# A change to a kernel

A Trainium2 kernel in raw Bass. Each change is traced through the code before it is run; then its result is given, and at the end why.

## The inputs

The reference program's inputs, by name, type and shape:

~~~text
L0_attn_x: float32 [1, 4096, 256]
L0_attn_W_attn: float32 [256, 768]
L0_attn_b_attn: float32 [768]
L0_attn_W_proj: float32 [256, 256]
L0_attn_b_proj: float32 [256]
L0_ffn_w1_w: float32 [1024, 256]
L0_ffn_w1_s: float32 [1024]
L0_ffn_w2_w: float32 [1024, 256]
L0_ffn_w2_s: float32 [1024]
L0_ffn_h1_w: float32 [1024, 1024]
L0_ffn_h1_s: float32 [1024]
L0_ffn_h2_w: float32 [1024, 1024]
L0_ffn_h2_s: float32 [1024]
L0_ffn_w3_w: float32 [256, 1024]
L0_ffn_w3_s: float32 [256]
~~~

## The kernel

This version passes the check below. Parts that the changes do not touch are left out, as marked.

~~~python
from contextlib import ExitStack
import concourse.bass as bass
from concourse import mybir
ALU = mybir.AluOpType
ACT = mybir.ActivationFunctionType
F32 = mybir.dt.float32
F32R = mybir.dt.float32r
I32 = mybir.dt.int32
BF16 = mybir.dt.bfloat16
U16 = mybir.dt.uint16
AX_X = mybir.AxisListType.X
P = 128
TB = 512
DMA = 16
EPS = 1e-5
# ... lines 16 to 22 stand in the diff
    sp.dma_start(shared.ident[:], dram["ident"]).then_inc(shared.const_loaded, DMA)
    sp.dma_start(shared.future[:], dram["future"]).then_inc(shared.const_loaded, DMA)
    rows = dram["alibi_k"].rearrange("r (n t) -> r n t", t=TB)
    for p in range(2):
        for j in range(4):
            sp.dma_start(shared.Ks[0:ALIBI, p, :, j], rows).then_inc(shared.const_loaded, DMA)
            sp.dma_start(shared.Ks[Q_ROWS:Q_ROWS + 2, p, :, j], rows[2:4]).then_inc(shared.const_loaded, DMA)
CONST_DMAS = 2 + 2 * 4 * 2
def project(nc, dram, T, C, H, shared):
    NT = T // TB
    KC = C // P
    MQK = 2 * C // P
    SUB = TB // P
# ... lines 36 to 42 stand in the diff
        def sem(name):
            return ctx.enter_context(nc.semaphore(name))
        xT = sb("xT", [P, 2, KC, TB], F32)
        w_qkv = sb("w_qkv", [P, KC, 3 * C], F32)
        b_qk = sb("b_qk", [P, MQK], F32)
        b_qk_scaled = sb("b_qk_scaled", [P, MQK], F32)
        b_v = sb("b_v", [P, C], F32)
        full = sb("full", [P, 2, TB], F32)
        rest = sb("rest", [P, 2, TB], F32)
        parts = sb("parts", [P, 4, 3, TB], BF16)
        v_ones = sb("v_ones", [P, 2, SUB, G, 4, 2, D], F32)
        qk_psum = ctx.enter_context(nc.psum_tensor("qk_psum", [P, MQK, TB], F32))
        v_psum = ctx.enter_context(nc.psum_tensor("v_psum", [P, SUB // 2, 2, C], F32))
        w_loaded = sem("w_loaded")
        x_loaded = [sem("x_loaded_0"), sem("x_loaded_1")]
        bias_ready = sem("bias_ready")
        ones_ready = sem("ones_ready")
# ... lines 60 to 67 left out
        waits_passed = sem("waits_passed")
        block = ctx.enter_context(nc.Block())
        @block.sync
        def _(sp):
# ... lines 72 to 74 left out
            for stored in (*parts_stored, *v_stored):
                sp.sem_inc(stored, 1)
            load_constants(sp, dram, shared, ALIBI + len(Q_PART) * D)
            part_dst = dram["parts"].rearrange("c (m p) (n t) -> n m p c t", p=P, t=TB)
            v_dst = dram["v_ones"].rearrange("g p (n s) e -> n g p s e", s=SUB)
            with sp.Fori(0, NT // 2) as i:
                for u in range(2):
                    for m in range(MQK):
                        sp.wait_ge(parts_ready, 2 * MQK * i + MQK * u + m + 3)
                        sp.sem_inc(waits_passed, 1)
                        sp.dma_start(part_dst[2 * i + u, m], parts[:, m]).then_inc(parts_stored[m], DMA)
                    sp.wait_ge(v_sb_ready, 2 * i + u + 2)
                    sp.sem_inc(waits_passed, 1)
                    for g in range(G):
# ... lines 89 to 93 left out
            for u in range(2):
                sp.wait_ge(v_stored[u], DMA * G * NT // 2 + 1)
        @block.tensor
        def _(pe):
            pe.sem_inc(v_ready, 2)
            pe.wait_ge(w_loaded, 3 * DMA)
            with pe.Fori(0, NT // 2) as i:
                for u in range(2):
                    pe.wait_ge(x_loaded[u], DMA * i + DMA)
                    for m in range(MQK):
                        pe.wait_ge(full_ready, 2 * MQK * i + MQK * u + m + 1)
                        for k in range(KC):
                            mm = nc.tensor.matmul(qk_psum[:, m, :], w_qkv[:, k, m * P:(m + 1) * P],
                                                  xT[:, u, k, :], start=k == 0, stop=k == KC - 1)
                        mm.then_inc(qk_ready, 1)
                    pe.wait_ge(v_sb_ready, 2 * i + u + 1)
                    for s in range(SUB):
                        for k in range(KC):
                            mm = nc.tensor.matmul(v_psum[:, s // 2, s % 2, :], xT[:, u, k, s * P:(s + 1) * P],
                                                  w_qkv[:, k, 2 * C:3 * C], start=k == 0, stop=k == KC - 1)
                    mm.then_inc(v_ready, 1)
        @block.scalar
        def _(act):
            act.sem_inc(full_ready, MQK)
# ... lines 118 to 131 left out
        def _(dve):
            dve.sem_inc(parts_ready, 2)
            dve.sem_inc(v_sb_ready, 1)
            nc.vector.memset(v_ones[:], 1.0).then_inc(ones_ready, 1)
# ... lines 136 to 139 left out
            dve.wait_ge(ones_ready, 1)
            with dve.Fori(0, NT // 2) as i:
                for u in range(2):
# ... lines 143 to 151 left out
                    dve.wait_ge(v_stored[u], DMA * G * i + 1)
                    for s in range(SUB):
                        add = nc.vector.tensor_add(
                            v_ones[:, u, s, :, :, 0, :].rearrange("p g j d -> p (g j) d"),
                            v_psum[:, s // 2, s % 2, :].rearrange("p (h d) -> p h d", d=D),
                            b_v[:].rearrange("p (h d) -> p h d", d=D))
                    add.then_inc(v_sb_ready, 1)
        @block.gpsimd
        def _(pool):
            x_src = dram["xT"].rearrange("(k p) (n t) -> n p k t", p=P, t=TB)
            with pool.Fori(0, NT // 2) as i:
                for u in range(2):
                    pool.wait_ge(v_ready, 2 * i + u + 1)
                    pool.sem_inc(waits_passed, 1)
                    pool.dma_start(xT[:, u], x_src[2 * i + u]).then_inc(x_loaded[u], DMA)
def plan(NT, SUB):
# ... lines 168 to 173 left out
    for p in range(2):
        for tb in range(NT):
            for c in range(chunks[tb]):
                for u in range(SUB):
                    blocks = min(8, SUB * tb + u + 1 - 8 * c)
                    heads = 4 if blocks <= 2 else 2 if blocks <= 4 else 1
                    for j in range(0, 4, heads):
                        if late and late[0][0] == len(ring):
                            ring.append(("turn", late.pop(0)[1]))
                        last = (c, u, j + heads) == (chunks[tb] - 1, SUB - 1, 4)
                        ring.append(("unit", (p, tb, u, j, heads, c, blocks, last)))
# ... lines 185 to 189 left out
    for n, (_, tb, s) in enumerate(steps):
# ... lines 191 to 195 left out
    for quarter in range(4 * len(steps)):
        start = r
        r = max([r] + [entries for at, entries in due if at <= quarter])
        ahead = [(work[entries] - max(done, work[start])) / (time_of[at] - time_of[quarter])
                 for at, entries in due if at > quarter]
# ... lines 201 to 207 left out
    assert ring_at[-1].stop == len(ring)
    return steps, first_step, chunks, ring, ring_at
def attention(nc, dram, T, C, H, F, shared):
    NT = T // TB
    NB = T // P
    SUB = TB // P
    D = C // H
    G = H // 4
    QK_ROWS = ALIBI + len(Q_PART) * D
    ROWS = QK_ROWS + 2
    steps, first_step, chunks, ring, ring_at = plan(NT, SUB)
    NSTEP, NTILE, NRING, NTB = len(steps), 4 * len(steps), len(ring), 2 * NT
    SLOTS = 3
    PSLOTS = 12
    LAG = 2
    assert NTILE % SLOTS == 0 and NTILE % PSLOTS == 0 and NRING % 2 == 0 and ROWS <= P
    with ExitStack() as ctx:
        def sb(name, shape, dt):
            return ctx.enter_context(nc.sbuf_tensor(name, shape, dt))
        def ps(name, shape, dt):
            return ctx.enter_context(nc.psum_tensor(name, shape, dt))
        def sem(name):
            return ctx.enter_context(nc.semaphore(name))
        Qs = sb("Qs", [P, NT, 4, TB], BF16)
        Vs = sb("Vs", [P, NB, 4, 2 * D], F32)
        probs = sb("probs", [P, PSLOTS, TB], F32)
        Ks, future, ident, seen_bits = shared.Ks, shared.future, shared.ident, shared.seen_bits
        chunk_max = sb("chunk_max", [P, NT, 4, SUB, chunks[-1]], F32)
        row_max = sb("row_max", [P, NT, 4, SUB], F32)
# ... lines 237 to 245 stand in the diff
        y_psum = ps("y_psum", [P, TB], F32)
        q_loaded = [sem(f"q_loaded_{c}") for c in range(NT)]
        k_loaded = [[sem(f"k_loaded_{p}_{c}") for c in range(NT)] for p in range(2)]
        v_loaded = [sem(f"v_loaded_{c}") for c in range(NT)]
        ring_ready = sem("ring_ready")
        ring_free = sem("ring_free")
        small_done = sem("small_done")
        neg_ready = sem("neg_ready")
        neg_rows_ready = sem("neg_rows_ready")
        max_loaded = sem("max_loaded")
        scores_ready = sem("scores_ready")
# ... lines 257 to 265 stand in the diff
        chunk_stored = sem("chunk_stored")
        waits_passed = sem("waits_passed")
        block = ctx.enter_context(nc.Block())
        def load_q(sp, g, c):
            sp.dma_start(Qs[0:ALIBI, c], dram["alibi_q"].rearrange("(g j) r (n t) -> g n r j t", j=4, t=TB)[g, c]
                         ).then_inc(q_loaded[c], DMA)
            for n, part in enumerate(Q_PART):
                src = dram["parts"][part].rearrange("(a g j d) (n t) -> a g n d j t", a=2, j=4, d=D, t=TB)
                sp.dma_start(Qs[ALIBI + n * D:ALIBI + (n + 1) * D, c], src[0, g, c]).then_inc(q_loaded[c], DMA)
        def load_k(sp, g, p, c):
            for n, part in enumerate(K_PART):
                src = dram["parts"][part].rearrange("(a g j d) (n t) -> a g n d j t", a=2, j=4, d=D, t=TB)
                sp.dma_start(Ks[ALIBI + n * D:ALIBI + (n + 1) * D, p, c], src[1, g, c]).then_inc(k_loaded[p][c], DMA)
        def load_v(sp, g, c):
            sp.dma_start(Vs[:, SUB * c:SUB * (c + 1)].rearrange("p s j e -> p s (j e)"),
                         dram["v_ones"][g, :, SUB * c:SUB * (c + 1), :]).then_inc(v_loaded[c], DMA)
        Q_DMAS, K_DMAS = 1 + len(Q_PART), len(K_PART)
        CHUNKS = dram["ffn_w"].shape[0] // (G // 2)
        quiet = [k for k in range(NTB) if k % NT >= 2][:CHUNKS]
        assert len(quiet) == CHUNKS and CHUNKS * (G // 2) == dram["ffn_w"].shape[0]
        @block.sync
        def _(sp):
# ... lines 288 to 302 left out
            with sp.Fori(0, G // 2 - 1) as i:
                next_q(i, 0, 2 * i + 1)
                next_v(i, 0, 2 * i + 1)
                for c in range(NT):
                    load_k(sp, 2 * i + 2, 0, c)
                next_q(i, 1, 2 * i + 2)
                next_v(i, 1, 2 * i + 2)
                for c in range(NT):
                    load_k(sp, 2 * i + 3, 1, c)
            next_q(G // 2 - 1, 0, G - 1)
            next_v(G // 2 - 1, 0, G - 1)
            sp.dma_start(shared.w_proj[:], dram["w_proj"].rearrange("(k p) n -> p k n", p=P)).then_inc(shared.early_loaded, DMA)
            for rows, name in ((shared.b_proj, "b_proj"), (shared.s5, "s5")):
                sp.dma_start(rows[:], dram[name].rearrange("p (a c) -> p a c", a=2)).then_inc(shared.early_loaded, DMA)
            sp.dma_start(shared.ident_f[:], dram["ident_f"]).then_inc(shared.early_loaded, DMA)
            sp.dma_start(shared.scales[:], dram["scales"]).then_inc(shared.early_loaded, DMA)
            sp.wait_ge(chunk_stored, DMA * dram["ffn_w"].shape[0])
# ... lines 320 to 326 stand in the diff
        def _(pe):
            pe.sem_inc(pv_done, PSLOTS // 4)
            pe.wait_ge(shared.const_loaded, CONST_DMAS * DMA)
            def ring_entry(i, r):
                kind, what = ring[r]
                pe.wait_ge(ring_free, NRING * i + r + 1)
                if kind == "turn":
                    pe.wait_ge(neg_ready, NTB * i + what + 1)
                    nc.tensor.transpose(max_psum[0:32, r % 2, 0:P // 2].bitcast(BF16),
                                        neg_parts[:, what % NT].rearrange("p c h u -> p (c h u)"), ident[:]
                                        ).then_inc(ring_ready, 1)
                    return
                if kind == "none":
                    nc.tensor.matmul(max_psum[:, r % 2, 0:P], ident[:], ident[:], start=True, stop=True
                                     ).then_inc(ring_ready, 1)
                    return
                p, tb, u, first, heads, c, blocks, _ = what
# ... lines 344 to 346 left out
                for h in range(heads):
                    q_block = Qs[0:QK_ROWS, tb, first + h, u * P:(u + 1) * P]
                    for b in range(0, blocks, SUB):
                        w = min(SUB, blocks - b) * P
                        diag = 8 * c + b + w // P == SUB * tb + u + 1
                        at = h * (8 // heads) * P + b * P
                        mm = nc.tensor.matmul(max_psum[:, r % 2, at:at + w], q_block,
                                              Ks[0:QK_ROWS, p, (8 * c + b) // SUB, first + h, 0:w],
                                              start=True, stop=not diag)
                        if diag:
                            mm = nc.tensor.matmul(max_psum[:, r % 2, at + w - P:at + w], ident[:], future[:],
                                                  start=False, stop=True)
                mm.then_inc(ring_ready, 1)
            def score_tile(i, n, j):
# ... lines 361 to 368 left out
                if diag:
                    mm = nc.tensor.matmul(out[:, 0:P], future[:], ident[:], start=False, stop=True)
                mm.then_inc(scores_ready, 1)
            def weigh(i, n):
                p, tb, s = steps[n]
                skip = max(0, s - SUB * tb) * P
                if s == 0:
                    pe.wait_ge(acc_copied, NTB * i + NT * p + tb + 1)
                if s == SUB * tb:
                    pe.wait_ge(v_loaded[tb], DMA * (2 * i + p + 1))
                pe.wait_ge(exp_done, NTILE * i + 4 * n + 4 + SLOTS)
                for j in range(4):
                    mm = nc.tensor.matmul(y_psum[32 * j:32 * j + 32, skip:TB], Vs[:, s, j, :],
                                          probs[:, (4 * n + j) % PSLOTS, 0:TB - skip],
                                          start=s == 0, stop=s == SUB * (tb + 1) - 1)
                mm.then_inc(pv_done, 1)
            with pe.Fori(0, G // 2) as i:
                for n in range(NSTEP):
                    p, tb, s = steps[n]
                    for j in range(4):
                        if s == 0 and j == 0:
                            if n == 0:
                                for r in ring_at[0]:
                                    ring_entry(i, r)
                            pe.wait_ge(max_loaded, 2 * DMA * (NTB * i + NT * p + tb + 1))
                        score_tile(i, n, j)
                        if j == 1 and n >= LAG:
                            weigh(i, n - LAG)
                        if n or j:
                            for r in ring_at[4 * n + j]:
                                ring_entry(i, r)
                for n in range(NSTEP - LAG, NSTEP):
                    weigh(i, n)
        @block.scalar
        def _(act):
            act.sem_inc(exp_done, SLOTS)
            act.sem_inc(acc_copied, 1)
# ... lines 406 to 420 stand in the diff
                    skip = max(0, s - SUB * tb) * P
                    act.wait_ge(pv_done, NSTEP * i + n + 1)
                    for j in range(4):
                        e = 4 * n + j
                        act.wait_ge(scores_ready, NTILE * i + e + 1)
                        nc.scalar.activation(probs[:, e % PSLOTS, 0:TB - skip], score_psum[:, e % SLOTS, 0:TB - skip],
                                             ACT.Exp).then_inc(exp_done, 1)
# ... lines 428 to 435 stand in the diff
        def _(dve):
            dve.sem_inc(ring_free, 2)
            def reduce_entry(i, r):
                kind, what = ring[r]
                dve.wait_ge(ring_ready, NRING * i + r + 1)
                if kind == "turn":
                    nc.vector.tensor_copy(neg_rows[:, what % NT], max_psum[0:32, r % 2, 0:P // 2].bitcast(BF16)
                                          ).then_inc(neg_rows_ready, 1)
                    dve.wait_ge(neg_rows_ready, NTB * i + what + 1)
                    dve.sem_inc(ring_free, 1)
                    return
                if kind == "none":
                    dve.sem_inc(ring_free, 1)
                    return
                p, tb, u, first, heads, c, blocks, last = what
                nc.vector.reduce_max(chunk_max[:, tb, first:first + heads, u, c],
                                     max_psum[:, r % 2].rearrange("p (h k) -> p h k", h=heads)[:, :, 0:blocks * P],
                                     AX_X).then_inc(ring_free, 1)
                if last:
                    small = 2 * (NTB * i + NT * p + tb)
                    dve.wait_ge(ring_free, NRING * i + r + 3)
                    nc.vector.reduce_max(row_max[:, tb], chunk_max[:, tb, :, :, 0:chunks[tb]], AX_X
                                         ).then_inc(small_done, 1)
                    dve.wait_ge(small_done, small + 1)
                    nc.vector.tensor_scalar_mul(neg_parts[:, tb, 0], row_max[:, tb], -1.0).then_inc(small_done, 1)
                    dve.wait_ge(small_done, small + 2)
# ... lines 462 to 476 stand in the diff
                dve.wait_ge(seen_step, at + 1)
                nc.vector.tensor_tensor(seen_bits[:], seen_bits[:], w_stage[:].bitcast(I32), ALU.bitwise_or
                                        ).then_inc(seen_step, 1)
            nc.vector.memset(seen_bits[:], 0).then_inc(seen_step, 1)
            with dve.Fori(0, G // 2) as i:
                for n in range(NSTEP):
                    p, tb, s = steps[n]
# ... lines 484 to 512 stand in the diff
                pool.wait_ge(chunk_loaded, DMA * at + DMA)
                pool.sem_inc(waits_passed, 1)
                pool.dma_start(dram["ffn_w_copy"][at], w_stage[:]).then_inc(chunk_stored, DMA)
                pool.wait_ge(seen_step, at + 2)
# ... lines 517 to 535 stand in the diff
    BANKS = SUB // 2
    KC = C // P
    KF = F // P
    G = H // 4
    D = C // H
    SPLITS = 3 * KF
    HT = 4 * KF
    EARLY_DMAS = 6
    RING = 4
    assert 2 * C == TB and KF > RING
    with ExitStack() as ctx:
        def sb(name, shape, dt):
            return ctx.enter_context(nc.sbuf_tensor(name, shape, dt))
        def ps(name, shape, dt):
            return ctx.enter_context(nc.psum_tensor(name, shape, dt))
        def sem(name):
# ... lines 552 to 566 stand in the diff
        x1 = sb("x1", [P, SUB, C], F32)
        x1_kept = sb("x1_kept", [P, SUB, C], F32)
        out_sb = sb("out_sb", [P, SUB, C], F32)
        x1T_hi = sb("x1T_hi", [P, KC, TB], F32R)
        x1T_lo = sb("x1T_lo", [P, KC, TB], F32R)
        gate = sb("gate", [P, 2, TB], F32)
        full = sb("full_f", [P, RING, TB], F32)
        hid_hi = sb("hid_hi", [P, 2, KF, TB], F32R)
        hid_lo = sb("hid_lo", [P, 2, KF, TB], F32R)
        stats = sb("stats", [P, SUB, 6], F32)
        moments = sb("moments", [P, SUB, 2], F32)
        var_eps = sb("var_eps", [P, SUB], F32)
        rstd = sb("rstd", [P, SUB], F32)
        row_psum = ps("row_psum", [P, BANKS, 2, C], F32)
        turn_psum = ps("turn_psum", [P, KC, TB], F32)
# ... lines 582 to 588 stand in the diff
        proj_ready = sem("proj_ready")
        z_ready = sem("z_ready")
        stat_step = sem("stat_step")
        var_ready = sem("var_ready")
        rstd_ready = sem("rstd_ready")
        x1_ready = sem("x1_ready")
        kept_ready = sem("kept_ready")
        kept_used = sem("kept_used")
        turned = sem("turned")
        x1T_hi_ready = sem("x1T_hi_ready")
        x1T_ready = sem("x1T_ready")
        hid_ready = sem("hid_ready")
        gate_ready = sem("gate_ready")
        gated = sem("gated")
        hi_ready = sem("hi_ready")
        lo_ready = sem("lo_ready")
        down_ready = sem("down_ready")
# ... lines 606 to 609 left out
        waits_passed = sem("waits_passed")
        block = ctx.enter_context(nc.Block())
        @block.sync
        def _(sp):
            sp.sem_inc(out_stored, 1)
            x_src = dram["x"].rearrange("(n s p) c -> n p s c", s=SUB, p=P)
            dst = dram["out"].rearrange("(n s p) c -> n p s c", s=SUB, p=P)
# ... lines 617 to 622 left out
            def store(t):
                sp.wait_ge(out_ready, SUB * t + SUB)
                sp.dma_start(dst[t], out_sb[:]).then_inc(out_stored, DMA)
            load(0, True)
            for lay, loaded in enumerate((w3_loaded, w4_loaded)):
                for k in range(KF):
                    sp.dma_start(w_late[:, KF * lay + k], dram["ffn_w_copy"][3 * KC + KF * lay + k]).then_inc(loaded, DMA)
# ... lines 630 to 637 left out
        def _(pool):
# ... lines 639 to 641 left out
                pool.wait_ge(var_ready, n + 1)
                nc.gpsimd.tensor_tensor(rstd[:], var_eps[:], minus_half[:], ALU.pow).then_inc(rstd_ready, 1)
            def keep(i):
                pool.wait_ge(x1_ready, SUB * i + SUB)
                pool.wait_ge(kept_used, i + 1)
                pool.sem_inc(waits_passed, 1)
                nc.gpsimd.tensor_copy(x1_kept[:], x1[:]).then_inc(kept_ready, 1)
            power(0)
            keep(0)
            power(1)
            with pool.Fori(1, NT - 1) as i:
                power(2 * i)
                keep(i)
                power(2 * i + 1)
            power(2 * NT - 2)
            keep(NT - 1)
            power(2 * NT - 1)
# ... lines 659 to 665 stand in the diff
                    for k in range(KC):
                        mm = nc.tensor.matmul(row_psum[:, s // 2, s % 2], yT[:, k, s * P:(s + 1) * P], w_proj[:, k],
                                              start=k == 0, stop=k == KC - 1)
                    if s % 2:
                        mm.then_inc(proj_ready, 1)
            def transpose(t):
                for s in range(SUB):
                    pe.wait_ge(x1_ready, SUB * t + s + 1)
                    for k in range(KC):
                        mm = nc.tensor.transpose(turn_psum[:, k, s * P:(s + 1) * P], x1[:, s, k * P:(k + 1) * P], ident[:])
                mm.then_inc(turned, 1)
            def layers(i, last, exact):
                def weights(ap):
                    return ap.bitcast(F32R) if exact else ap
                def parts(hi, lo):
                    return enumerate((hi, lo) if exact else (hi.bitcast(F32), lo.bitcast(F32)))
                pe.wait_ge(x1T_ready, KC * i + KC)
                for m in range(KF):
                    if m >= 2:
                        pe.wait_ge(gated, KF * i + m + 1)
                    for t, w in enumerate((w1, w2)):
                        for k in range(KC):
                            for c, part in parts(x1T_hi[:, k], x1T_lo[:, k]):
                                mm = nc.tensor.matmul(hid_psum[:, (2 * m + t) % RING], weights(w[:, k, m * P:(m + 1) * P]),
                                                      part, start=(k, c) == (0, 0), stop=(k, c) == (KC - 1, 1))
                        mm.then_inc(hid_ready, 1)
                for lay, (w, loaded) in enumerate(((w3, w3_loaded), (w4, w4_loaded))):
                    pe.wait_ge(loaded, DMA * KF)
                    for m in range(KF):
# ... lines 695 to 699 left out
                        for k in range(KF):
                            if m == 0:
                                pe.wait_ge(lo_ready, before + k + 1 + RING)
                            for c, part in parts(hid_hi[:, lay, k], hid_lo[:, lay, k]):
                                mm = nc.tensor.matmul(hid_psum[:, m % RING], weights(w[:, k, m * P:(m + 1) * P]),
                                                      part, start=(k, c) == (0, 0), stop=(k, c) == (KF - 1, 1))
                        mm.then_inc(hid_ready, 1)
                        if not last and (lay, m) == PROJECT_AFTER:
                            project_out(i + 1, False)
                        if not last and (lay, m) == TRANSPOSE_AFTER:
                            transpose(i + 1)
                if not last:
                    pe.wait_ge(z_ready, BANKS * i + 2 * BANKS + 1)
                else:
                    pe.wait_ge(z2_ready, BANKS * i + 1)
                for s in range(SUB):
                    for k in range(KF):
                        if s == 0:
                            pe.wait_ge(lo_ready, SPLITS * i + 2 * KF + k + 1 + RING)
                        for c, part in parts(hid_hi[:, 0, k, s * P:(s + 1) * P], hid_lo[:, 0, k, s * P:(s + 1) * P]):
                            mm = nc.tensor.matmul(row_psum[:, s // 2, s % 2], part, weights(w5[:, k]),
                                                  start=(k, c) == (0, 0), stop=(k, c) == (KF - 1, 1))
                    if s % 2:
# ... lines 723 to 730 stand in the diff
            with pe.If(beyond == 0):
                with pe.Fori(0, NT - 1) as i:
                    layers(i, False, True)
                layers(NT - 1, True, True)
            with pe.Else():
                with pe.Fori(0, NT - 1) as i:
                    layers(i, False, False)
                layers(NT - 1, True, False)
        @block.scalar
        def _(act):
            act.wait_ge(early_loaded, EARLY_DMAS * DMA)
            def split_x1T(t):
                act.wait_ge(turned, t + 1)
                for k in range(KC):
                    nc.scalar.activation(x1T_hi[:, k], turn_psum[:, k], ACT.Copy).then_inc(x1T_hi_ready, 1)
            def layers(i, last):
                def gate_hi(m):
                    act.wait_ge(gated, KF * i + m + 3)
                    nc.scalar.activation(hid_hi[:, 0, m], full[:, m % RING], ACT.Copy).then_inc(hi_ready, 1)
                for m in range(KF):
                    act.wait_ge(hid_ready, HT * i + 2 * m + 1)
                    act.wait_ge(gated, KF * i + m + 1)
                    nc.scalar.activation(gate[:, m % 2], hid_psum[:, (2 * m) % RING], ACT.Silu,
                                         scale=scales[:, 0, m:m + 1]).then_inc(gate_ready, 1)
# ... lines 755 to 757 left out
                for lay in range(2):
                    for m in range(KF):
                        n = KF * (1 + lay) + m
                        act.wait_ge(hid_ready, HT * i + KF + n + 1)
                        act.wait_ge(lo_ready, SPLITS * i + n + 1)
                        nc.scalar.activation(full[:, m % RING], hid_psum[:, m % RING], ACT.Gelu,
                                             scale=scales[:, 2 + lay, m:m + 1])
                        nc.scalar.activation(hid_hi[:, 1 - lay, m], hid_psum[:, m % RING], ACT.Gelu,
                                             scale=scales[:, 2 + lay, m:m + 1]).then_inc(hi_ready, 1)
                        if not last and (lay, m) == TRANSPOSE_AFTER:
                            split_x1T(i + 1)
            split_x1T(0)
            with act.Fori(0, NT - 1) as i:
                layers(i, False)
            layers(NT - 1, True)
        @block.vector
        def _(dve):
            dve.sem_inc(z_ready, 1)
            dve.sem_inc(z2_ready, 1)
# ... lines 777 to 788 stand in the diff
            def moments_of(n, src):
                for s in range(SUB):
                    nc.vector.bn_stats(stats[:, s], src[:, s]).then_inc(stat_step, 1)
                dve.wait_ge(stat_step, 2 * SUB * n + SUB)
                dve.sem_inc(waits_passed, 1)
                for s in range(SUB):
                    nc.vector.bn_aggr(moments[:, s], stats[:, s]).then_inc(stat_step, 1)
                dve.wait_ge(stat_step, 2 * SUB * n + 2 * SUB)
                nc.vector.tensor_scalar_add(var_eps[:], moments[:, :, 1], EPS).then_inc(var_ready, 1)
            def normalise(n, src, dst, ready):
                dve.wait_ge(rstd_ready, n + 2)
                for s in range(SUB):
                    nc.vector.tensor_scalar(dst[:, s], src[:, s], moments[:, s, 0:1], rstd[:, s:s + 1],
                                            ALU.subtract, ALU.mult).then_inc(ready, 1)
            def first_sum(t, n):
                dve.wait_ge(x_loaded, DMA * t + DMA)
                for b in range(BANKS):
# ... lines 806 to 825 left out
            def split_x1T(t):
                for k in range(KC):
                    dve.wait_ge(x1T_hi_ready, KC * t + k + 1)
                    nc.vector.tensor_sub(x1T_lo[:, k], turn_psum[:, k], x1T_hi[:, k].bitcast(F32)).then_inc(x1T_ready, 1)
            def layers(i, first, last):
# ... lines 831 to 834 left out
                                         ).then_inc(lo_ready, 1)
                for m in range(KF):
                    dve.wait_ge(gate_ready, KF * i + m + 1)
                    dve.wait_ge(hid_ready, HT * i + 2 * m + 2)
                    dve.wait_ge(lo_ready, SPLITS * i + m + 1)
                    nc.vector.scalar_tensor_tensor(out=full[:, m % RING], in0=hid_psum[:, (2 * m + 1) % RING],
                                                   scalar=scales[:, 1, m:m + 1], in1=gate[:, m % 2],
                                                   op0=ALU.mult, op1=ALU.mult).then_inc(gated, 1)
                    if m >= 1:
                        split(m - 1)
                split(KF - 1)
                if not first:
                    dve.wait_ge(x1_ready, SUB * i + SUB)
                    second_sum(i - 1, 2 * i)
                split(KF)
                split(KF + 1)
                if not first:
# ... lines 852 to 857 stand in the diff
                        first_sum(i + 1, 2 * i + 1)
                    if not last and (0, m - 1) == PROJECT_AFTER:
                        dve.wait_ge(kept_ready, i + 1)
                        normalise(2 * i + 1, z, x1, x1_ready)
                for m in range(KF):
                    split(2 * KF + m)
                    if not last and (1, m) == TRANSPOSE_AFTER:
                        split_x1T(i + 1)
            first_sum(0, 0)
            normalise(0, z, x1, x1_ready)
            split_x1T(0)
            layers(0, True, False)
            with dve.Fori(1, NT - 1) as i:
                layers(i, False, False)
            layers(NT - 1, False, True)
            dve.wait_ge(x1_ready, SUB * NT)
            second_sum(NT - 1, 2 * NT - 1)
            normalise_out(NT - 1, 2 * NT - 1)
class Shared:
    pass
def build(nc, dram, T, C, H, F):
    KC, KF, NT = C // P, F // P, T // TB
    with ExitStack() as ctx:
        def sb(name, shape, dt):
            return ctx.enter_context(nc.sbuf_tensor(name, shape, dt))
        def sem(name):
# ... lines 884 to 890 stand in the diff
        shared.s5 = sb("s5", [P, 2, C], F32)
        shared.scales = sb("scales", [P, 4, KF], F32)
# ... lines 893 to 904 stand in the diff
def kernel(**inputs):
    import numpy as np
    import concourse.bacc as bacc
    from concourse import mybir as _mybir
    from concourse.bass_utils import run_bass_kernel_spmd
    x = np.ascontiguousarray(inputs["L0_attn_x"])[0]
    T, C = x.shape
    H = 16
    F = inputs["L0_ffn_w1_w"].shape[0]
    w_attn = np.ascontiguousarray(inputs["L0_attn_W_attn"])
    b_attn = np.ascontiguousarray(inputs["L0_attn_b_attn"])
    def bf16_bits(a):
        return (np.ascontiguousarray(a, dtype=np.float32).view(np.uint32) >> 16).astype(np.uint16)
    def rows(v):
        return np.ascontiguousarray(np.broadcast_to(v, (128, v.shape[0])))
    def columns(v):
        return np.ascontiguousarray(np.asarray(v).reshape(-1, 128).T)
    def chunks(w):
        blocks = np.asarray(w).T.reshape(-1, 128, w.shape[0]).transpose(1, 0, 2)
        return blocks.reshape(128, -1, F).transpose(1, 0, 2)
    pos = np.arange(T)
    slope = 0.5 ** np.arange(1, H + 1)[:, None]
    alibi_k = np.stack([pos % 128, pos - pos % 128, np.ones(T), np.ones(T)])
    alibi_q = np.stack([slope + 0 * pos, slope + 0 * pos, -slope * (pos % 128), -slope * (pos - pos % 128)], axis=1)
    future = np.where(np.arange(128)[None, :] > np.arange(128)[:, None], -1e30, 0.0)
    arrays = {
# ... lines 931 to 933 left out
        "b_qk": columns(b_attn[:2 * C]),
        "b_v": rows(b_attn[2 * C:]),
        "w_proj": np.ascontiguousarray(inputs["L0_attn_W_proj"]),
        "b_proj": rows(np.tile(np.asarray(inputs["L0_attn_b_proj"]), 2)),
        "ffn_w": np.concatenate([chunks(inputs[f"L0_ffn_{n}_w"]) for n in ("w1", "w2", "w3", "h1", "h2")]),
        "scales": np.ascontiguousarray(np.stack([columns(inputs[f"L0_ffn_{n}_s"]) for n in ("w1", "w2", "h1", "h2")], 1)),
        "s5": rows(np.tile(np.asarray(inputs["L0_ffn_w3_s"]), 2)),
        "ident_f": np.eye(128, dtype=np.float32),
        "ident": bf16_bits(np.eye(128)),
# ... lines 943 to 947 left out
    dram = {}
    for name, a in arrays.items():
        ap = nc.dram_tensor(name + "_dram", a.shape, _mybir.dt.from_np(a.dtype), kind="ExternalInput").ap()
        dram[name] = ap.bitcast(_mybir.dt.bfloat16) if a.dtype == np.uint16 else ap
    dram["parts"] = nc.dram_tensor("parts_dram", (3, 2 * C, T), _mybir.dt.bfloat16, kind="Internal").ap()
    dram["v_ones"] = nc.dram_tensor("v_ones_dram", (H // 4, 128, T // 128, 128), _mybir.dt.float32, kind="Internal").ap()
    dram["yT"] = nc.dram_tensor("yT_dram", (H // 4, 128, T), _mybir.dt.float32, kind="Internal").ap()
    dram["ffn_w_copy"] = nc.dram_tensor("ffn_w_copy_dram", arrays["ffn_w"].shape, _mybir.dt.float32, kind="Internal").ap()
    dram["out"] = nc.dram_tensor("out_dram", (T, C), _mybir.dt.float32, kind="ExternalOutput").ap()
    build(nc, dram, T, C, H, F)
    r = run_bass_kernel_spmd(nc, [{k + "_dram": v for k, v in arrays.items()}], core_ids=[0])
    return r.results[0]["out_dram"].reshape(1, T, C)
~~~

## The check

Each version is built for the chip and then run in the instruction-level simulator with its race detector on. The run must end, and the outputs must be finite and agree with the reference within bounds. A version can fail by a data race, a semaphore race, a deadlock, NaN or inf, wrong values, a read of memory that it has not written, or a refusal by the build. The simulator fills memory that was never written with NaN and refuses most reads of bytes that still belong to an earlier tile.

## Change 1, to the kernel above

~~~diff
--- before.py
+++ after.py
@@ -16,7 +16,8 @@
 Q_PART = (0, 0, 1, 0, 2, 1)
 K_PART = (0, 1, 0, 2, 0, 1)
 ALIBI = 4
-PROJECT_AFTER = (0, 3)
+HEAD = 16
+PROJECT_AFTER = (0, 5)
 TRANSPOSE_AFTER = (1, 1)
 BEYOND_F32R = 0xFFF
 def load_constants(sp, dram, shared, Q_ROWS):
@@ -36,7 +37,7 @@
     D = C // H
     G = H // 4
     SCALE = float(D) ** -0.5
-    assert NT % 2 == 0 and 2 * D == 32
+    assert NT % 2 == 0 and D == HEAD and 2 * D == 32
     with ExitStack() as ctx:
         def sb(name, shape, dt):
             return ctx.enter_context(nc.sbuf_tensor(name, shape, dt))
@@ -237,9 +238,6 @@
         neg_parts = sb("neg_parts", [P, NT, 2, 4, SUB], BF16)
         neg_rows = sb("neg_rows", [32, NT, P], BF16)
         acc = sb("acc", [P, 2, TB], F32)
-        recip = sb("recip", [P, 2, TB], F32)
-        recip_y = sb("recip_y", [P, 2, TB], F32)
-        y_out = sb("y_out", [P, 2, TB], F32)
         w_stage = sb("w_stage", [P, F], F32)
         max_psum = ps("max_psum", [P, 2, 2 * TB], F32)
         score_psum = ps("score_psum", [P, SLOTS, TB], F32)
@@ -257,9 +255,6 @@
         exp_done = sem("exp_done")
         pv_done = sem("pv_done")
         acc_copied = sem("acc_copied")
-        norm_step = sem("norm_step")
-        norm_ready = sem("norm_ready")
-        y_ready = sem("y_ready")
         y_stored = [sem("y_stored_0"), sem("y_stored_1")]
         seen_step = sem("seen_step")
         chunk_loaded = sem("chunk_loaded")
@@ -320,7 +315,6 @@
             w_early = shared.w_early
             sp.dma_start(w_early[:], dram["ffn_w_copy"][0:w_early.shape[1]].rearrange("n p f -> p n f")
                          ).then_inc(shared.early_loaded, DMA)
-            sp.wait_ge(y_ready, NTB * (G // 2 - 1) + NT + 5)
             sp.wait_ge(y_stored[0], DMA * (NT * (G // 2 - 1) + NT // 2 + 1) + 1)
             load_rows(sp, dram, shared, 0)
         @block.tensor
@@ -406,15 +400,12 @@
             for b in range(2):
                 act.sem_inc(y_stored[b], 1)
             y_dst = dram["yT"].rearrange("g p (n t) -> g n p t", t=TB)
-            def store_y(i, k):
-                act.wait_ge(y_ready, NTB * i + k + 3)
-                act.dma_start(y_dst[2 * i + k // NT, k % NT], y_out[:, k % 2]).then_inc(y_stored[k % 2], DMA)
             def take_sums(i, k):
                 act.wait_ge(pv_done, NSTEP * i + first_step[k + 1] + PSLOTS // 4)
-                act.wait_ge(y_ready, NTB * i + k + 1)
+                act.wait_ge(y_stored[k % 2], DMA * (NT * i + k // 2) + 1)
                 nc.scalar.activation(acc[:, k % 2], y_psum[:], ACT.Copy).then_inc(acc_copied, 1)
-                if k >= 2:
-                    store_y(i, k - 2)
+                act.wait_ge(acc_copied, NTB * i + k + 2)
+                act.dma_start(y_dst[2 * i + k // NT, k % NT], acc[:, k % 2]).then_inc(y_stored[k % 2], DMA)
             with act.Fori(0, G // 2) as i:
                 for n in range(NSTEP):
                     p, tb, s = steps[n]
@@ -428,8 +419,6 @@
                         if s == LAG - 1 and n >= LAG and j == 2:
                             take_sums(i, NT * p + tb - 1)
                 take_sums(i, NTB - 1)
-                store_y(i, NTB - 2)
-                store_y(i, NTB - 1)
             for b in range(2):
                 act.wait_ge(y_stored[b], DMA * NT * (G // 2) + 1)
         @block.vector
@@ -462,15 +451,6 @@
                     nc.vector.scalar_tensor_tensor(out=neg_parts[:, tb, 1], in0=row_max[:, tb], scalar=-1.0,
                                                    in1=neg_parts[:, tb, 0], op0=ALU.mult, op1=ALU.subtract
                                                    ).then_inc(neg_ready, 1)
-            def invert(i, k, u):
-                dve.wait_ge(acc_copied, NTB * i + k + 2)
-                nc.vector.reciprocal(recip[:, k % 2, u * P:(u + 1) * P], acc[:, k % 2, u * P:(u + 1) * P]
-                                     ).then_inc(norm_step, 1)
-            def norm(i, k):
-                dve.wait_ge(norm_step, SUB * (NTB * i + k + 1))
-                dve.sem_inc(waits_passed, 1)
-                nc.vector.stream_shuffle(recip_y[:, k % 2], recip[:, k % 2],
-                                         [D + r % D for r in range(32)]).then_inc(norm_ready, 1)
             def see_chunk(i, n):
                 at = CHUNKS * i + n
                 dve.wait_ge(chunk_loaded, DMA * at + DMA)
@@ -484,29 +464,25 @@
                     for j in range(4):
                         for r in ring_at[4 * n + j]:
                             reduce_entry(i, r)
-                        if s == LAG and n >= 4:
-                            invert(i, NT * p + tb - 1, j)
-                        if s == LAG + 1 and n >= 4 and j == 0:
-                            norm(i, NT * p + tb - 1)
                     if s == 6 and NT * p + tb in quiet:
                         see_chunk(i, quiet.index(NT * p + tb))
-                for u in range(SUB):
-                    invert(i, NTB - 1, u)
-                norm(i, NTB - 1)
+            low_step = shared.low_step
+            dve.wait_ge(seen_step, dram["ffn_w"].shape[0] + 1)
+            nc.vector.tensor_scalar(seen_bits[:], seen_bits[:], BEYOND_F32R, None, ALU.bitwise_and).then_inc(low_step, 1)
+            dve.wait_ge(low_step, 1)
+            nc.vector.reduce_max(shared.low_bits[:], seen_bits[:], AX_X).then_inc(low_step, 1)
+            dve.wait_ge(low_step, 2)
+            nc.vector.tensor_copy(shared.low_bits_f[:], shared.low_bits[:]).then_inc(low_step, 1)
+            for k in range(C // P):
+                normalise_y(dve, nc, shared, 0, k)
         @block.gpsimd
         def _(pool):
-            pool.sem_inc(y_ready, 2)
             def send_max(i, k):
                 pool.wait_ge(neg_rows_ready, NTB * i + k + 1)
                 pool.sem_inc(waits_passed, 1)
                 for part in range(2):
                     pool.dma_start(Qs[QK_ROWS + part:QK_ROWS + part + 1, k % NT].rearrange("p j t -> p (j t)"),
                                    neg_rows[16 * part:16 * part + 16, k % NT]).then_inc(max_loaded, DMA)
-            def scale_y(i, k):
-                pool.wait_ge(norm_ready, NTB * i + k + 1)
-                pool.wait_ge(y_stored[k % 2], DMA * (NT * i + k // 2) + 1)
-                nc.gpsimd.tensor_tensor(y_out[:, k % 2], acc[:, k % 2], recip_y[:, k % 2], ALU.mult
-                                        ).then_inc(y_ready, 1)
             def see_chunk(i, n):
                 at = CHUNKS * i + n
                 pool.dma_start(w_stage[:], dram["ffn_w"][at]).then_inc(chunk_loaded, DMA)
@@ -517,19 +493,24 @@
                 pool.wait_ge(chunk_stored, DMA * at + DMA)
                 pool.sem_inc(waits_passed, 1)
             with pool.Fori(0, G // 2) as i:
-                send_max(i, 0)
-                for k in range(1, NTB):
+                for k in range(NTB):
                     send_max(i, k)
-                    scale_y(i, k - 1)
                     if k in quiet:
                         see_chunk(i, quiet.index(k))
-                scale_y(i, NTB - 1)
 def load_rows(sp, dram, shared, t):
-    src = dram["yT"].rearrange("g (j e) (n t) -> n g j e t", e=32, t=TB)
-    G, D, rows = src.shape[1], 16, 4 * 16
-    for g in range(G):
+    src = dram["yT"].rearrange("g (j e) (n t) -> n g j e t", e=2 * HEAD, t=TB)
+    rows = 4 * HEAD
+    for g in range(src.shape[1]):
         at = rows * g % P
-        sp.dma_start(shared.yT[at:at + rows, rows * g // P], src[t, g, :, 0:D]).then_inc(shared.y_loaded, DMA)
+        for dst, e in ((shared.yT, 0), (shared.sums, HEAD)):
+            sp.dma_start(dst[at:at + rows, rows * g // P], src[t, g, :, e:e + HEAD]).then_inc(shared.y_loaded, DMA)
+def normalise_y(dve, nc, shared, t, k):
+    yT, sums = shared.yT, shared.sums
+    loads = 2 * DMA * (yT.shape[1] * P // (4 * HEAD))
+    dve.wait_ge(shared.y_loaded, loads * t + loads)
+    nc.vector.reciprocal(sums[:, k], sums[:, k]).then_inc(shared.inverted, 1)
+    dve.wait_ge(shared.inverted, yT.shape[1] * t + k + 1)
+    nc.vector.tensor_mul(yT[:, k], yT[:, k], sums[:, k]).then_inc(shared.y_ready, 1)
 def ffn(nc, dram, T, C, H, F, shared):
     NT = T // TB
     SUB = TB // P
@@ -552,15 +533,13 @@
             return ctx.enter_context(nc.semaphore(name))
         w_late = sb("w_late", [P, 2 * KF, F], F32)
         w_early, w_proj, b_proj, s5 = shared.w_early, shared.w_proj, shared.b_proj, shared.s5
-        scales, ident, yT, seen_bits = shared.scales, shared.ident_f, shared.yT, shared.seen_bits
-        early_loaded, y_loaded = shared.early_loaded, shared.y_loaded
+        scales, ident = shared.scales, shared.ident_f
+        yT, early_loaded = shared.yT, shared.early_loaded
         w1, w2 = w_early[:, 0:KC], w_early[:, KC:2 * KC]
         w5 = w_early[:, 2 * KC:3 * KC].rearrange("p a (b n) -> p (a b) n", n=C)
         w3, w4 = w_late[:, 0:KF], w_late[:, KF:2 * KF]
         minus_half = sb("minus_half", [P, SUB], F32)
         ones = sb("ones", [P, 1], F32)
-        low_bits = sb("low_bits", [P, 1], I32)
-        low_bits_f = sb("low_bits_f", [P, 1], F32)
         low_sum = sb("low_sum", [1, 1], I32)
         x = sb("x", [P, SUB, C], F32)
         z = sb("z", [P, SUB, C], F32)
@@ -582,7 +561,7 @@
         hid_psum = ps("hid_psum", [P, RING, TB], F32)
         w3_loaded = sem("w3_loaded")
         w4_loaded = sem("w4_loaded")
-        low_step = sem("low_step")
+        ones_ready = sem("ones_ready_f")
         low_summed = sem("low_summed")
         branch_ready = sem("branch_ready")
         x_loaded = sem("x_loaded_f")
@@ -659,7 +638,7 @@
         @block.tensor
         def _(pe):
             def project_out(t, first):
-                pe.wait_ge(y_loaded, DMA * G * t + DMA * G)
+                pe.wait_ge(shared.y_ready, KC * t + KC)
                 if not first:
                     pe.wait_ge(z2_ready, BANKS * t - BANKS + 1)
                 for s in range(SUB):
@@ -723,8 +702,9 @@
                         mm.then_inc(down_ready, 1)
             pe.wait_ge(early_loaded, EARLY_DMAS * DMA)
             project_out(0, True)
-            pe.wait_ge(low_step, 4)
-            nc.tensor.matmul(turn_psum[0:1, 0, 0:1], low_bits_f[:], ones[:], start=True, stop=True).then_inc(low_summed, 1)
+            pe.wait_ge(shared.low_step, 3)
+            pe.wait_ge(ones_ready, 1)
+            nc.tensor.matmul(turn_psum[0:1, 0, 0:1], shared.low_bits_f[:], ones[:], start=True, stop=True).then_inc(low_summed, 1)
             pe.wait_ge(branch_ready, 1)
             transpose(0)
             beyond = pe.value_load(low_sum[0:1, 0:1])
@@ -777,12 +757,7 @@
             dve.sem_inc(kept_used, 1)
             dve.sem_inc(gated, 2)
             dve.sem_inc(lo_ready, RING)
-            nc.vector.memset(ones[:], 1.0).then_inc(low_step, 1)
-            nc.vector.tensor_scalar(seen_bits[:], seen_bits[:], BEYOND_F32R, None, ALU.bitwise_and).then_inc(low_step, 1)
-            dve.wait_ge(low_step, 2)
-            nc.vector.reduce_max(low_bits[:], seen_bits[:], AX_X).then_inc(low_step, 1)
-            dve.wait_ge(low_step, 3)
-            nc.vector.tensor_copy(low_bits_f[:], low_bits[:]).then_inc(low_step, 1)
+            nc.vector.memset(ones[:], 1.0).then_inc(ones_ready, 1)
             dve.wait_ge(low_summed, 1)
             nc.vector.tensor_copy(low_sum[:], turn_psum[0:1, 0, 0:1]).then_inc(branch_ready, 1)
             dve.wait_ge(early_loaded, EARLY_DMAS * DMA)
@@ -852,6 +827,8 @@
                     normalise_out(i - 1, 2 * i)
                 for m in range(2, KF):
                     split(KF + m)
+                    if not last and m - 2 < KC:
+                        normalise_y(dve, nc, shared, i + 1, m - 2)
                     if not last and (0, m) == PROJECT_AFTER:
                         if not first:
                             dve.wait_ge(out_ready, SUB * i)
@@ -884,7 +861,6 @@
             return ctx.enter_context(nc.semaphore(name))
         shared = Shared()
         shared.const_loaded = sem("const_loaded")
-        shared.seen_bits = sb("seen_bits", [P, F], I32)
         shared.w_early = sb("w_early", [P, 3 * KC, F], F32)
         shared.w_proj = sb("w_proj", [P, KC, C], F32)
         shared.b_proj = sb("b_proj", [P, 2, C], F32)
@@ -893,12 +869,19 @@
         shared.ident_f = sb("ident_f", [P, P], F32)
         shared.early_loaded = sem("early_loaded")
         shared.yT = sb("yT", [P, KC, TB], F32)
+        shared.sums = sb("sums", [P, KC, TB], F32)
         shared.y_loaded = sem("y_loaded")
+        shared.inverted = sem("inverted")
+        shared.y_ready = sem("y_ready")
+        shared.low_bits = sb("low_bits", [P, 1], I32)
+        shared.low_bits_f = sb("low_bits_f", [P, 1], F32)
+        shared.low_step = sem("low_step")
         with nc.sbuf_tensor("Ks", [P, 2, NT, 4, TB], BF16) as Ks, nc.sbuf_tensor("future", [P, P], BF16) as future, \
-                nc.sbuf_tensor("ident", [P, P], BF16) as ident:
+                nc.sbuf_tensor("ident", [P, P], BF16) as ident, nc.sbuf_tensor("seen_bits", [P, F], I32) as seen_bits:
             shared.Ks = Ks
             shared.future = future
             shared.ident = ident
+            shared.seen_bits = seen_bits
             project(nc, dram, T, C, H, shared)
             attention(nc, dram, T, C, H, F, shared)
         ffn(nc, dram, T, C, H, F, shared)
~~~

### Trace

1. Hunks in order.
- Constants: `HEAD = 16`, `PROJECT_AFTER` (0,3) → (0,5), and an assert on D.
- Attention memory: `recip`, `recip_y`, `y_out` go, with semaphores `norm_step`, `norm_ready`, `y_ready`.
- SP tail: the `y_ready` wait goes.
- ACT: `take_sums` waits on `y_stored`, copies `y_psum` to `acc`, waits on `acc_copied`, and stores `acc`.
- DVE: `invert` and `norm` go. A tail computes `low_bits` and runs `normalise_y(…, 0, k)`.
- Pool: `scale_y` goes. The loop is now `send_max` plus `see_chunk`.
- `load_rows`: loads `yT` and `sums`. `normalise_y` is new.
- FFN: `project_out` waits on `y_ready`, `ones_ready` is new, and `normalise_y` runs at m = 2, 3.
- Shared: `sums`, `inverted`, `y_ready`, `low_*` are added, and `seen_bits` moves to the inner scope.

2. Sizes. 2C = TB gives C = 256, so KC = 2, D = 16, G = 4. `ffn_w` has 3·KC + 2·KF chunks, and half of them is CHUNKS = 3 + KF. `quiet` offers 2(NT−2) places and the assert needs all CHUNKS. With KF ≥ 5, NT is at least 6. F = 1024, NT = 8 fits: KF = 8, CHUNKS = 11, 12 places. F follows from the printed shape of `L0_ffn_w1_w`, [1024, 256].

3. Does FFN space still fit at KF = 8? The ffn tensors are `w_late` 65536, hid pair 65536, five row tiles 20480, x1T pair 8192, `gate` 4096, `full` 8192 and small ones about 184, which makes 172216. Shared: `w_early` 24576, projection and rows 6144, `scales` 128, `ident_f` 512, `yT` and `sums` 8192, low ones 8, which makes 39560. The total of 211776 is below the limit of about 212,800. The old `seen_bits` took the same 4096 bytes that `sums` takes now.

4. ACT chain. For i = 1, k = 8, `take_sums` waits for 16·(8+4)+1 = 193, which is the twelve earlier even stores. For k = 0, i = 0 it waits for 1, the initial increment. The copy brings `acc_copied` to NTB·i+k+2, and that is the value waited for before the DMA. One store per parity is in flight, so `acc` is not overwritten early.

5. Is SP's wait exact without `y_ready`? It asks for 16·13+1 = 209 on `y_stored[0]`: i = 1, k = 8 is the thirteenth even store. The fourteenth, k = 10, is issued only after ACT itself has seen 209. All four tb = 0 stores are even, so the reads of `load_rows` are covered.

6. `normalise_y`: `loads` = 2·16·(256/64) = 128, matching 4 groups × 2 DMAs × 16. `inverted` is waited for at 2t+k+1, and the multiply follows. All operands are SBUF F32. PE waits for 2t+2. The overwrite guard of `load` lies in left-out lines. If it follows `proj_ready`, it also covers `sums`, since the projection waits for `y_ready`.

7. FFN order. At m = 2, 3 DVE normalises t = i+1. PE asks for it after layer-0 m = 5, whose ring slot needs only earlier splits. DVE does `first_sum` at m = 5 and `normalise` at m = 6, which exists for KF = 8. `transpose` comes at (1,1), later. No cycle shows in the printed lines.

8. Low bits. `seen_step` reaches 1 + 22 = 23 and the tail waits for 23. `low_step` then steps 1, 2, 3 and PE waits for 3 plus `ones_ready`. The writes of `low_bits_f` precede its read.

9. Pool waits that left with `scale_y`. The old order was `send_max(k)`, `scale_y(k-1)`, `send_max(k+1)`. `scale_y(k-1)` waited on `norm_ready`, hence on `acc_copied` for k−1. ACT does that copy in tile k at s = 1, j = 2, after `scores_ready` of tile k's first scores, and PE issues those only after `pe.wait_ge(max_loaded, 2 * DMA * (… + 1))` for k. So the DMAs of k+1 were issued only after that wait for k had passed. Now `send_max(k+1)` waits only on `neg_rows_ready`.

10. Does PE order restore this? `neg_rows_ready` for k+1 follows the "turn" entry of k+1, so the question is whether that entry can precede the start of tile k. `plan` spreads ring work by rates toward every later deadline (`ahead`). Entries per tile for tb = 0..7 are 6, 16, 22, 32, 38, 48, 54, 64, 280 in all. Tile lengths are 4(tb+1) steps. From the start of (0,7) to the start of (1,7) there are 144 steps, so, taking entries as the measure of work, about 1.9 entries per step. The 32 steps of (0,7) hold about 62 entries, while tb = 0, 1, 2 of p = 1 need 44. Turns 8, 9 and 10 would come before PE waits for tile 8. Lines 201–207, which use the rate, are left out, so this placement is inferred from `ahead`.

11. Consequence. PE's wait for tile 8 asks `max_loaded` ≥ 2·16·9 = 288. The DMAs of k = 9 and 10 also add to it and nothing orders them after this wait. Pool never waits for the completion of k = 8. The Trainium skill's DMA page states that two DMAs in flight on one semaphore let later engines' early completions fill the count, and that DMAs through the same engine are not ordered. Sharing the gpsimd queue is therefore no help. The wait can be met by different increments, and rows `QK_ROWS` of `Qs[:, 0]` could be read before landing.

12. Could `send_max(k)` hit rows still read for k−NT? Units of k need the new Q chunk. Their wait is in left-out lines 344–346, so this is not decided and adds nothing.

13. Ranking: the shared count on `max_loaded` comes first, as a missing order rather than a numeric error. A data race on the Qs maximum rows is its companion. The ACT, SP and FFN chains hold on the printed lines. The forecast is a semaphore race in attention, around the change from p = 0 to p = 1, with the hidden planner lines as the remaining doubt.

Verdict before the run: it fails with a semaphore race (chance of passing: 22 in 100).

### Result

The version failed with a semaphore race.

~~~text
SemaphoreRace: PE (I-6361) waits for semaphore $161 max_loaded >= 288, which can be met by Pool (I-19300) (incremented it to 272), Pool (I-19301) (incremented it to 288) and also by Pool (I-19312) (incremented it to 336), Pool (I-19313) (incremented it to 352): on hardware the wait may pass after either.
~~~

## Trying a fix

Steps 9 to 11 found it: PE's `max_loaded >= 288` is tile 8's wait, 272 and 288 are tile 8's two DMAs, 336 and 352 tile 10's. `send_max` must order each pair behind the previous pair's completion, which the removed `scale_y` did indirectly.

~~~diff
--- before.py
+++ after.py
@@ -483,5 +483,7 @@
                 for part in range(2):
                     pool.dma_start(Qs[QK_ROWS + part:QK_ROWS + part + 1, k % NT].rearrange("p j t -> p (j t)"),
-                                   neg_rows[16 * part:16 * part + 16, k % NT]).then_inc(max_loaded, DMA)
+                                    neg_rows[16 * part:16 * part + 16, k % NT]).then_inc(max_loaded, DMA)
+                pool.wait_ge(max_loaded, 2 * DMA * (NTB * i + k + 1))
+                pool.sem_inc(waits_passed, 1)
             def see_chunk(i, n):
                 at = CHUNKS * i + n
~~~

Pool now waits for 288 before it issues tile 9's DMAs, so every later increment is ordered after those that PE counts; the same holds across iterations of `i`. Pool waits only for DMAs already issued, so no cycle appears, and no memory is added. The remaining doubt is a second fault behind this one: reuse of the `Qs` rows or the guard of `load`, both resting on left-out lines. Chance of passing: 82 in 100.

The patched version passed the check.

The run confirms that Pool's wait after each pair ends the race (no chip run). The patch cures the fault. It gives up overlapping a pair with `see_chunk`'s `w_stage` load, a hold tiles in `quiet` may not need. "`send_max` must order each pair" is too strong: increments ordered after PE's wait are safe too, and the old loop put no `scale_y` between `send_max(i, 0)` and `send_max(i, 1)`.

## Why change 1 failed

An increment that a wait did not count, and that could meet it in place of one that it counted, is safe only when it is ordered after that wait or after the increments that the wait counted. The message names two that are ordered after neither: tile 10's increments can meet the wait that counted tile 8's. The Trainium skill's DMA page adds that two in-flight DMAs on one semaphore can fill the count early, with stale data observed on trn2. A chip could therefore read the maximum rows in `Qs` before they land (not run).

Before the change, `scale_y(i, k - 1)` stood behind `send_max(i, k)`, and its `norm_ready` wait hung on PE's wait for tile k. After a tile in `quiet`, `see_chunk` still holds Pool by its `seen_step` wait. Tiles with `k % NT < 2`, such as 8 and 9 at NT = 8, are not in `quiet`, so only `neg_rows_ready` gated the `send_max` after them.

The trace in hindsight. The cause was reached. Steps 9 to 11 decided it: the removed `scale_y` waits, the ring's lead and the shared threshold. Step 9 is too wide: "the DMAs of k+1 were issued only after that wait for k had passed" fails as derived for k = 0, since the old loop ran `send_max(i, 0)` then `send_max(i, 1)` with no `scale_y` between; there the order rested on ring placement. Its last sentence, "Now `send_max(k+1)` waits only on `neg_rows_ready`", is false for k in `quiet`, where `see_chunk` stands between and waits for `chunk_loaded`, `chunk_stored` and `seen_step`; it holds for k = 8 and 9, which the forecast needs. Step 10's placement rested on left-out planner lines; its 280, 144 (from start to start), 62 and 44 recount correctly, and the result confirms the lead. Step 12 stayed open on left-out lines; the patched version passed without a change there. The early `Qs` read named as companion in step 13 was not reported as a separate data race; in the patched version PE's count for a tile can be filled only by the pairs up to that tile.

To carry over. When a change removes work from a queue that also issues DMAs, list the waits that left with it, and check that each later increment of a shared semaphore is still ordered after the earlier tile's wait or after the increments that this wait counted.
